# A change to a kernel

A Trainium2 kernel in Tile for eight cores. Each change is traced through the code before it is run; then its result is given, and at the end why.

## The inputs

From the reference program:

~~~python
kernel_name = 'mk_seq_preln_d1_jaxref_r4_f7f46e'
_drawn_inputs = setup_float32
def setup_float32(seed: int=0):
    np.random.seed(seed)
    _w = jnp.asarray
    def _L0_attn_setup():
        import jax, jax.numpy as jnp
        import numpy as np
        B, S, D, N = (16, 512, 256, 16)
        key = jax.random.key(0)
        ks = jax.random.split(key, 8)
        sc = lambda d: 1.0 / np.sqrt(d)
        return {'x': jax.random.normal(ks[0], (B, S, D), jnp.float32), 'WA': jax.random.normal(ks[1], (N, D), jnp.float32) * sc(D), 'WB': jax.random.normal(ks[2], (N, D), jnp.float32) * sc(D), 'WC': jax.random.normal(ks[3], (D, N), jnp.float32) * sc(N), 'WD': jax.random.normal(ks[4], (D, D), jnp.float32) * sc(D), 'bD': jax.random.normal(ks[5], (D,), jnp.float32) * 0.01, 'Wg': jax.random.normal(ks[6], (D, D), jnp.float32) * sc(D), 'bg': jax.random.normal(ks[7], (D,), jnp.float32) * 0.01}
    _L0_attn_in = _L0_attn_setup()
    def _L0_ffn_setup():
        import jax, jax.numpy as jnp
        import numpy as np
        B, S, H = (2, 512, 256)
        E, K, F_EXP, F_SHARED = (16, 2, 128, 256)
        key = jax.random.key(0)
        ks = jax.random.split(key, 9)
        sc = 1.0 / np.sqrt(H)
        scf = 1.0 / np.sqrt(F_EXP)
        scfs = 1.0 / np.sqrt(F_SHARED)
        return {'x': jax.random.normal(ks[0], (B, S, H), dtype=jnp.float32), 'router_w': jax.random.normal(ks[1], (H, E), dtype=jnp.float32) * sc, 'gate_w': jax.random.normal(ks[2], (E, H, F_EXP), dtype=jnp.float32) * sc, 'up_w': jax.random.normal(ks[3], (E, H, F_EXP), dtype=jnp.float32) * sc, 'down_w': jax.random.normal(ks[4], (E, F_EXP, H), dtype=jnp.float32) * scf, 'shared_gate_w': jax.random.normal(ks[5], (H, F_SHARED), dtype=jnp.float32) * sc, 'shared_up_w': jax.random.normal(ks[6], (H, F_SHARED), dtype=jnp.float32) * sc, 'shared_down_w': jax.random.normal(ks[7], (F_SHARED, H), dtype=jnp.float32) * scfs}
    _L0_ffn_in = _L0_ffn_setup()
    _d = {'L0_attn_x': _L0_attn_in['x'], 'L0_attn_WA': _L0_attn_in['WA'], 'L0_attn_WB': _L0_attn_in['WB'], 'L0_attn_WC': _L0_attn_in['WC'], 'L0_attn_WD': _L0_attn_in['WD'], 'L0_attn_bD': _L0_attn_in['bD'], 'L0_attn_Wg': _L0_attn_in['Wg'], 'L0_attn_bg': _L0_attn_in['bg'], 'L0_ffn_router_w': _L0_ffn_in['router_w'], 'L0_ffn_gate_w': _L0_ffn_in['gate_w'], 'L0_ffn_up_w': _L0_ffn_in['up_w'], 'L0_ffn_down_w': _L0_ffn_in['down_w'], 'L0_ffn_shared_gate_w': _L0_ffn_in['shared_gate_w'], 'L0_ffn_shared_up_w': _L0_ffn_in['shared_up_w'], 'L0_ffn_shared_down_w': _L0_ffn_in['shared_down_w']}
    _x0 = _d['L0_attn_x']
    _d['L0_attn_x'] = jax.random.normal(jax.random.fold_in(jax.random.key(0), 1), (16, 512, 256), dtype=_x0.dtype)
    del _x0
    return _d
def setup_float32(seed=0):
    import zlib
    import numpy as np
    out = dict(_drawn_inputs(seed))
    spreads = {}
    factors = {'L0_attn_bD': 7.758, 'L0_attn_bg': 8.0}
    for name, (base, spread) in spreads.items():
        noise = np.random.default_rng([zlib.crc32(name.encode()), seed]).standard_normal(out[name].shape)
        drawn = base * np.exp(spread * noise) if base else spread * noise
        out[name] = jnp.asarray(drawn.astype(out[name].dtype))
    for name, factor in factors.items():
        out[name] = (out[name] * factor).astype(out[name].dtype)
    return out
def setup_inputs():
    return {k: jnp.asarray(v).astype(jnp.bfloat16) for k, v in setup_float32(0).items()}
~~~

## The kernel

This version passes the check below.

~~~python
import concourse.bass as bass
from concourse import mybir
from concourse.libnrt import PhysicalAddress
from concourse.replica_groups import logical_to_physical_core_id, get_dma_mask_from_physical
from concourse.masks import make_identity
BF = mybir.dt.bfloat16
F32 = mybir.dt.float32
I32 = mybir.dt.int32
U32 = mybir.dt.uint32
AF = mybir.ActivationFunctionType
OP = mybir.AluOpType
AX = mybir.AxisListType
ET = mybir.EngineType
E = 16
P = 128
TS = 112
NO = 1024 // (TS + 1)
NT = E + NO
NS = NT * TS
BIG = 8388608.0
def input_shard_spec():
    return {"L0_attn_x": (("core_a", "core_b", "hbm"), None, None)}
def kernel(tc, ins, outs):
    nc = tc.nc
    out = outs[0]
    with (
        tc.sbuf_pool(name="const", bufs=1) as cp,
        tc.sbuf_pool(name="work", bufs=3) as wp,
        tc.sbuf_pool(name="half", bufs=2) as hp,
        tc.sbuf_pool(name="small", bufs=8) as sp,
        tc.sbuf_pool(name="xg", bufs=5) as xp,
    ):
        rx = cp.tile([P, 8, 2, 4, 256], BF, name="rx")
        osb = [cp.tile([P, 4, 256], BF, name=f"osb{h}") for h in range(2)]
        with tc.collective(replica_groups=[list(range(8))], shared_outs=[rx[:]], sems=6) as cc:
            sems = iter(cc.sems)
            def send(pieces):
                sent = [(next(sems), h, slice(j0, j0 + nj)) for h, j0, nj in pieces]
                for arm in tc.SwitchCoreId([ET.Pool], n=128):
                    rank = arm.logical % 8
                    if rank == 0:
                        if sent[0][0] is cc.sems[0]:
                            cc.wait_entry_barrier(synchronizes=[rx[:]])
                    else:
                        dst = PhysicalAddress.from_phys(
                            logical_to_physical_core_id(arm.logical - rank, arm.node_id_4), node_id=arm.node_id_4)
                        mask = get_dma_mask_from_physical(arm.pa.phys, dst.phys)
                        for sem, h, js in sent:
                            cc.remote_dma(rx[:, rank, h, js, :], osb[h][:, js, :], remote_sem=sem,
                                          pid=dst.pnc, routing_id=dst.rid, dma_engine_mask=mask)
                return sent
            def store(sent):
                ov = out[:, :, :].rearrange("(r h) (p j) d -> h r p j d", h=2, p=P)
                for sem, h, js in sent:
                    nc.scalar.dma_start(out=ov[h, 0][:, js, :], in_=osb[h][:, js, :])
                for arm in tc.SwitchCoreId([ET.Pool, ET.SP], n=128):
                    if arm.logical % 8 == 0:
                        inc = 0
                        for r in range(1, 8):
                            src = logical_to_physical_core_id(arm.logical + r, arm.node_id_4)
                            inc += bin(get_dma_mask_from_physical(src, arm.pa.phys)).count("1")
                        for sem, h, js in sent:
                            cc.wait_inc(sem, inc, acquire=[rx[:, :, h, js, :]])
                            nc.sync.dma_start(out=ov[h, 1:8][:, :, js, :].rearrange("r p j d -> p r j d"), in_=rx[:, 1:8, h, js, :])
            with (
                tc.psum_pool(name="psT", bufs=2) as pst,
                tc.psum_pool(name="psM", bufs=4) as psm,
                tc.psum_pool(name="psV", bufs=2) as psv,
            ):
                K(tc, nc, ins, cp, wp, hp, sp, xp, pst, psm, psv, osb, send, store).run()
class K:
    def __init__(self, tc, nc, ins, cp, wp, hp, sp, xp, pst, psm, psv, osb, send, store):
        self.__dict__.update(locals())
    def t(self, shape, dt=BF):
        return self.pst.tile(shape, dt, name="t")
    def m(self, shape, dt=F32):
        return self.psm.tile(shape, dt, name="m")
    def v(self, shape, dt=F32):
        return self.psv.tile(shape, dt, name="v")
    def run(self):
        self.setup()
        self.ln1(0)
        self.zx(0, (0, 1))
        self.scan(0)
        self.ln1(1)
        self.zx(0, (2, 3))
        self.scan(1)
        self.gate(0)
        self.rank(0)
        self.zx(1, range(4))
        self.gate(1)
        self.rank(1)
        self.route(1)
        self.dispatch(1, self.ix)
        self.sel = [slice(e, e + 1) for e in range(E)]
        self.experts([(0, t) for t in range(0, E, 4)])
        self.shared_gu(0)
        self.route(0)
        self.slots(0)
        self.gather(0)
        self.weights(0)
        self.shared_d(0)
        self.slots(1)
        self.weights(1)
        self.experts([(1, t) for t in range(0, E, 4)])
        self.combine(0, (3,))
        self.overflow()
        self.gather(1, (0,))
        s0 = self.send([(0, 0, 2), (0, 2, 2)])
        self.gather(1, (1, 2, 3))
        self.shared_gu(1)
        self.shared_d(1)
        for j in range(4):
            self.combine(1, (j,))
        s2 = self.send([(1, j, 1) for j in range(4)])
        self.store(s0 + s2)
    def setup(self):
        nc, cp, ins = self.nc, self.cp, self.ins
        V = nc.vector
        ident = self.ident = cp.tile([P, P], BF, name="ident")
        make_identity(nc, ident[:])
        mhalf = self.mhalf = cp.tile([P, 4], F32, name="mhalf")
        V.memset(mhalf[:], -0.5)
        warm = cp.tile([P, 512], BF, name="warm")
        V.memset(warm[:], 0.0)
        pwm = self.m([P, 512])
        for i in range(9):
            nc.tensor.matmul(pwm[:], warm[:, 0:128], warm[:], start=True, stop=True)
        wab = cp.tile([48, 256], BF, name="wab")
        V.memset(wab[:], 0.0)
        wb = self.wb = cp.tile([P, 512], BF, name="wb")
        V.memset(wb[:], 0.0)
        wcT = self.wcT = cp.tile([P, 256], BF, name="wcT")
        V.memset(wcT[:], 0.0)
        self.hsx = []
        for b in range(2):
            h = cp.tile([P, 512], BF, name=f"hsx{b}")
            V.memset(h[:], 0.0)
            V.memset(h[0:1, :], 1.0)
            self.hsx.append(h)
        zt = cp.tile([P, 1, 256], BF, name="zt")
        V.memset(zt[:], 0.0)
        dum = cp.tile([1, 1], F32, name="dum")
        nc.scalar.activation(out=dum[:], in_=mhalf[0:1, 0:1], func=AF.Silu)
        ones = self.ones = cp.tile([P, P], BF, name="ones")
        V.memset(ones[:], 1.0)
        tri = self.tri = cp.tile([P, P], BF, name="tri")
        nc.gpsimd.affine_select(out=tri[:], in_=ones[:], pattern=[[1, P]], compare_op=OP.is_gt, fill=0.0,
                                base=0, channel_multiplier=-1)
        ioi = cp.tile([P, 16], I32, name="ioi")
        nc.gpsimd.iota(ioi[:], pattern=[[1, 16]], base=0, channel_multiplier=0)
        iop = cp.tile([P, 1], I32, name="iop")
        nc.gpsimd.iota(iop[:], pattern=[[1, 1]], base=0, channel_multiplier=1)
        self.ioe = cp.tile([P, 16], F32, name="ioe")
        self.late = [V.tensor_copy(out=self.ioe[:], in_=ioi[:])]
        self.iopf = cp.tile([P, 1], F32, name="iopf")
        self.late.append(V.tensor_copy(out=self.iopf[:], in_=iop[:]))
        self.one17 = cp.tile([P, 17], F32, name="one17")
        V.memset(self.one17[:], 1.0)
        self.dse = cp.tile([P, 16], F32, name="dse")
        V.tensor_scalar(out=self.dse[:], in0=self.ioe[:], scalar1=-float(TS), scalar2=float((E - 1) * TS), op0=OP.mult, op1=OP.add)
        self.off = cp.tile([P, 16], BF, name="off")
        V.memset(self.off[:], -(TS + 1) / 2.0 / P)
        io4i = cp.tile([P, 4 * TS], I32, name="io4i")
        nc.gpsimd.iota(io4i[:], pattern=[[1, TS], [0, 4]], base=1, channel_multiplier=0)
        self.io4 = cp.tile([P, 1, TS, 4], BF, name="io4")
        self.late.append(V.tensor_copy(out=self.io4[:, 0].rearrange("p s e -> p (s e)"), in_=io4i[:]))
        self.tq = []
        for b in range(2):
            tq = cp.tile([P, 17], F32, name=f"tq{b}")
            V.memset(tq[:, 0:1], 0.0)
            self.tq.append(tq)
        x = ins["L0_attn_x"]
        xt = self.xt = [cp.tile([P, 4, 256], BF, name=f"xt{b}") for b in range(2)]
        wgd = cp.tile([P, 4, 256], BF, name="wgd")
        wc = cp.tile([P, 2, 16], BF, name="wc")
        rw = self.rw = cp.tile([P, 2, 16], BF, name="rw")
        gw = self.gw = cp.tile([P, 2, E, 128], BF, name="gw")
        uw = self.uw = cp.tile([P, 2, E, 128], BF, name="uw")
        dw = self.dw = cp.tile([P, E, 256], BF, name="dw")
        sgw = self.sgw = cp.tile([P, 2, 2, 128], BF, name="sgw")
        suw = self.suw = cp.tile([P, 2, 2, 128], BF, name="suw")
        sdw = self.sdw = cp.tile([P, 2, 256], BF, name="sdw")
        S, A = nc.sync.dma_start, nc.scalar.dma_start
        for q in range(2):
            S(out=xt[0][:, 2 * q:2 * q + 2, :], in_=x[0].rearrange("(p j) d -> p j d", p=P)[:, 2 * q:2 * q + 2, :])
        S(out=xt[1][:], in_=x[1].rearrange("(p j) d -> p j d", p=P))
        A(out=wab[0:16, :], in_=ins["L0_attn_WA"][:, :])
        A(out=wab[32:48, :], in_=ins["L0_attn_WB"][:, :])
        A(out=wgd[:, 0:2, :], in_=ins["L0_attn_Wg"].rearrange("(c p) d -> p c d", p=P))
        S(out=wgd[:, 2:4, :], in_=ins["L0_attn_WD"].rearrange("(c p) d -> p c d", p=P))
        S(out=wc[:], in_=ins["L0_attn_WC"].rearrange("(c p) n -> p c n", p=P))
        S(out=wb[0:1, 0:256], in_=ins["L0_attn_bg"].rearrange("(a d) -> a d", a=1))
        S(out=wb[0:1, 256:512], in_=ins["L0_attn_bD"].rearrange("(a d) -> a d", a=1))
        S(out=rw[:], in_=ins["L0_ffn_router_w"].rearrange("(c p) e -> p c e", p=P))
        self.xs, self.ys = [], []
        for b in range(2):
            xs = nc.dram_tensor(f"xs{b}", [NS, 256], BF)
            self.xs.append(xs)
            self.ys.append(nc.dram_tensor(f"ys{b}", [NS, 256], BF))
        S(out=sgw[:], in_=ins["L0_ffn_shared_gate_w"].rearrange("(c p) (e f) -> p c e f", p=P, f=128))
        S(out=suw[:], in_=ins["L0_ffn_shared_up_w"].rearrange("(c p) (e f) -> p c e f", p=P, f=128))
        S(out=sdw[:], in_=ins["L0_ffn_shared_down_w"].rearrange("(e p) h -> p e h", p=P))
        for b in range(2):
            S(out=self.ys[b][E * TS:NS, :].rearrange("(p a) d -> p a d", p=TS), in_=zt[0:TS].broadcast_to([TS, NO, 256]))
            n0 = 0 if b else E
            S(out=self.xs[b][n0 * TS:NS, :].rearrange("(p a) d -> p a d", p=TS), in_=zt[0:TS].broadcast_to([TS, NT - n0, 256]))
        for c in range(2):
            S(out=gw[:, c], in_=ins["L0_ffn_gate_w"].rearrange("e (c p) f -> c p e f", p=P)[c])
            S(out=uw[:, c], in_=ins["L0_ffn_up_w"].rearrange("e (c p) f -> c p e f", p=P)[c])
        S(out=dw[:], in_=ins["L0_ffn_down_w"].rearrange("e p h -> p e h"))
        wabT = self.wabT = cp.tile([P, 2, 48], BF, name="wabT")
        wgdT = self.wgdT = cp.tile([P, 2, 512], BF, name="wgdT")
        pa = self.m([P, 2, 48], BF)
        for k in range(2):
            nc.tensor.transpose(pa[:, k, :], wab[:, k * 128:(k + 1) * 128], ident[0:48, 0:48])
        self.late2 = [V.tensor_copy(out=wabT[:], in_=pa[:])]
        for k in range(2):
            pw = self.m([P, 512], BF)
            for q in range(4):
                nc.tensor.transpose(pw[:, q * 128:(q + 1) * 128], wgd[:, q, k * 128:(k + 1) * 128], ident[:])
            if k == 0:
                nc.scalar.copy(out=wgdT[:, k, :], in_=pw[:])
            else:
                self.late2.append(V.tensor_copy(out=wgdT[:, k, :], in_=pw[:]))
        pc = self.m([16, 256], BF)
        for q in range(2):
            nc.tensor.transpose(pc[:, q * 128:(q + 1) * 128], wc[:, q, :], ident[:])
        nc.scalar.copy(out=wcT[32:48, :], in_=pc[:])
        nc.scalar.mul(out=wb[32:48, 256:512], in_=pc[:], mul=-1.0)
        pr = self.m([P, 16])
        for k in range(2):
            nc.tensor.matmul(pr[:], self.ones[:], rw[:, k, :], start=(k == 0), stop=(k == 1))
        self.rwm = cp.tile([P, 16], BF, name="rwm")
        nc.scalar.mul(out=self.rwm[:], in_=pr[:], mul=-1.0 / 256)
        self.x1 = [cp.tile([P, 4, 256], F32, name=f"x1_{b}") for b in range(2)]
        self.xn2 = [cp.tile([P, 4, 256], BF, name=f"xn2_{b}") for b in range(2)]
        self.x2T = [cp.tile([P, 2, 512], BF, name=f"x2T{b}") for b in range(2)]
        self.idx, self.c12, self.emap, self.inc, self.lg, self.m8, self.xT, self.fin, self.novt = ([None] * 2 for _ in range(9))
        self.sh = [[cp.tile([P, 512], BF, name=f"sh{b}{e}") for e in range(2)] for b in range(2)]
        self.mx = [cp.tile([P, 2, 4], F32, name=f"mx{b}") for b in range(2)]
        self.rs2 = [cp.tile([P, 4, 1], F32, name=f"rs2_{b}") for b in range(2)]
        self.x1T = [cp.tile([P, 2, 512], BF, name=f"x1T{b}") for b in range(2)]
        self.xg, self.st, self.ps = {}, {}, {}
        self.zps, self.last_ab, self.pows = [[], []], None, []
        self.scans, self.tms, self.xns, self.xna, self.x2l, self.ranks = [], [], [], [], [], [None, None]
        self.yg2 = cp.tile([P, 8, 256], BF, name="yg2")
        self.yg = [cp.tile([P, 8, 256], BF, name=f"yg{b}") for b in range(2)]
    def stats(self, src, js):
        nc, sp = self.nc, self.sp
        n = len(js)
        st = sp.tile([P, n, 6], F32, name="st")
        mv = sp.tile([P, n, 2], F32, name="mv")
        rs = sp.tile([P, n], F32, name="rs")
        ve = sp.tile([P, n], F32, name="ve")
        for i, j in enumerate(js):
            nc.vector.bn_stats(out=st[:, i, :], in_=src[:, j, :])
            nc.vector.bn_aggr(out=mv[:, i, :], in_=st[:, i, :])
        self.ve = nc.vector.tensor_scalar(out=ve[:], in0=mv[:, :, 1], scalar1=1e-5, scalar2=None, op0=OP.add)
        i = nc.gpsimd.tensor_tensor(out=rs[:], in0=ve[:], in1=self.mhalf[:, 0:n], op=OP.pow)
        self.pows.append(i)
        return mv, rs
    def after(self, inst, prev, reason):
        self.tc.add_manual_dep(inst.ins, prev.ins.name,
                               mybir.DependencyInfo(mybir.DependencyClass.NoSync, mybir.DependencyReason.DATA), reason=reason)
    def ln1(self, b):
        nc, wp, hp = self.nc, self.wp, self.hp
        V = nc.vector
        xt = self.xt[b]
        xn = hp.tile([P, 4, 256], BF, name="xn")
        xT = self.xT[b] = hp.tile([P, 2, 128, 4], BF, name="xT")
        for js in ((0, 1), (2, 3)):
            mv, rs = self.stats(xt, js)
            nc.gpsimd.tensor_scalar(out=self.mx[b][:, 0, js[0]:js[0] + 2], in0=mv[:, :, 0], scalar1=1.0, scalar2=None, op0=OP.mult)
            nc.gpsimd.tensor_scalar(out=self.mx[b][:, 1, js[0]:js[0] + 2], in0=mv[:, :, 0], scalar1=-1.0, scalar2=None, op0=OP.mult)
            for i, j in enumerate(js):
                n = V.tensor_scalar(out=xn[:, j, :], in0=xt[:, j, :], scalar1=mv[:, i, 0:1], scalar2=rs[:, i:i + 1],
                                op0=OP.subtract, op1=OP.mult)
                if b == 1 and js[0]:
                    self.after(n, self.scans[0], "the first half goes first")
                if b == 0 and j == 1:
                    for o in self.late2:
                        self.after(o, n, "the rows go first")
                if b == 0 and j == 3:
                    for o in self.late:
                        self.after(o, n, "the rows go first")
                pt = self.t([P, 2, 128])
                for k in range(2):
                    nc.tensor.transpose(pt[:, k, :], xn[:, j, k * 128:(k + 1) * 128], self.ident[:])
                nc.scalar.copy(out=xT[:, :, :, j], in_=pt[:])
    def zx(self, b, js):
        nc, xT = self.nc, self.xT[b]
        for j in js:
            zp = self.m([P, 512])
            self.zps[b].append(zp)
            i = nc.tensor.matmul(zp[:], xT[:, 0, :, j], self.wgdT[:, 0, :], start=True, stop=False)
            if self.last_ab is not None:
                self.after(i, self.last_ab, "the scan waits for those")
            nc.tensor.matmul(zp[:], xT[:, 1, :, j], self.wgdT[:, 1, :], start=False, stop=False)
    def scan(self, b):
        nc, wp = self.nc, self.wp
        V = nc.vector
        hsx, xT = self.hsx[b], self.xT[b]
        pab = self.t([48, 512], F32)
        xTf = xT[:].rearrange("p k t j -> p k (t j)")
        for k in range(2):
            last = nc.tensor.matmul(pab[:], self.wabT[:, k, :], xTf[:, k, :], start=(k == 0), stop=(k == 1))
        a_sb = wp.tile([48, 512], F32, name="a_sb")
        nc.scalar.activation(out=a_sb[32:48, :], in_=pab[0:16, :], func=AF.Tanh)
        i = V.tensor_tensor_scan(out=hsx[32:48, :], data0=a_sb[32:48, :], data1=pab[32:48, :], initial=0.0,
                             op0=OP.mult, op1=OP.add)
        self.last_ab = last
        self.scans.append(i)
    def gate(self, b):
        nc, wp, sp = self.nc, self.wp, self.sp
        V = nc.vector
        xt, hsx, xT = self.xt[b], self.hsx[b], self.xT[b]
        hv = hsx[:].rearrange("p (t j) -> p t j", j=4)
        zps = self.zps[b]
        x1, xn2 = self.x1[b], self.xn2[b]
        x1v = self.x1T[b][:].rearrange("p k (j t) -> p k j t", j=4)
        for js in ((0, 1), (2, 3)):
            for j in js:
                vp = self.v([P, 256])
                zp = zps[j]
                nc.tensor.matmul(vp[:], self.ident[:], xt[:, j, :], start=True, stop=False)
                nc.tensor.matmul(zp[:], hv[:, :, j], self.wb[:], start=False, stop=True)
                nc.tensor.matmul(vp[:], hv[:, :, j], self.wcT[:], start=False, stop=True)
                th = wp.tile([P, 256], F32, name="th")
                nc.scalar.activation(out=th[:], in_=zp[:, 0:256], func=AF.Tanh, scale=0.5)
                tm = wp.tile([P, 256], F32, name="tm")
                i = V.scalar_tensor_tensor(out=tm[:], in0=th[:], scalar=1.0, in1=zp[:, 256:512], op0=OP.subtract, op1=OP.mult)
                self.tms.append(i)
                if b == 1:
                    self.after(i, self.xns[0], "the first half goes first")
                V.scalar_tensor_tensor(out=x1[:, j, :], in0=tm[:], scalar=-0.5, in1=vp[:], op0=OP.mult, op1=OP.add)
                xb = wp.tile([P, 256], BF, name="xb")
                if j % 2:
                    last = V.tensor_scalar(out=xb[:], in0=x1[:, j, :], scalar1=self.mx[b][:, 0, j:j + 1], scalar2=None, op0=OP.subtract)
                else:
                    nc.scalar.activation(out=xb[:], in_=x1[:, j, :], func=AF.Identity, bias=self.mx[b][:, 1, j:j + 1])
                pt = self.t([P, 2, 128])
                for k in range(2):
                    nc.tensor.transpose(pt[:, k, :], xb[:, k * 128:(k + 1) * 128], self.ident[:])
                x2l = nc.scalar.copy(out=x1v[:, :, j, :], in_=pt[:])
            mv, rs = self.stats(x1, js)
            if b == 0 and js[0] == 0:
                self.after(self.scans[1], self.ve, "the first half goes first")
            nm = sp.tile([P, 1], F32, name="nm")
            V.scalar_tensor_tensor(out=nm[:], in0=mv[:, 0, 0:1], scalar=-1.0, in1=rs[:, 0:1], op0=OP.mult, op1=OP.mult)
            nc.gpsimd.tensor_scalar(out=self.rs2[b][:, js[0]:js[0] + 2, 0], in0=rs[:], scalar1=1.0, scalar2=None, op0=OP.mult)
            for i, j in enumerate(js):
                if i == 0:
                    xna = nc.scalar.activation(out=xn2[:, j, :], in_=x1[:, j, :], func=AF.Identity, scale=rs[:, 0:1], bias=nm[:])
                    self.after(xna, x2l, "the router goes first")
                else:
                    nc.gpsimd.tensor_scalar(out=xn2[:, j, :], in0=x1[:, j, :], scalar1=mv[:, i, 0:1], scalar2=rs[:, i:i + 1],
                                            op0=OP.subtract, op1=OP.mult)
        self.xns.append(last)
        self.xna.append(xna)
        self.x2l.append(x2l)
    def x2t(self, b):
        nc = self.nc
        x2v = self.x2T[b][:].rearrange("p k (j t) -> p k j t", j=4)
        for j in range(4):
            pt = self.t([P, 2, 128])
            for k in range(2):
                nc.tensor.transpose(pt[:, k, :], self.xn2[b][:, j, k * 128:(k + 1) * 128], self.ident[:])
            nc.scalar.copy(out=x2v[:, :, j, :], in_=pt[:])
    def rank(self, b):
        nc, wp, hp = self.nc, self.wp, self.hp
        V = nc.vector
        x1v = self.x1T[b][:].rearrange("p k (j t) -> p k j t", j=4)
        lp = self.t([P, 4, 16], F32)
        for j in range(4):
            for k in range(2):
                nc.tensor.matmul(lp[:, j, :], x1v[:, k, j, :], self.rw[:, k, :], start=(k == 0), stop=False, skip_group_check=True)
                self.logit = nc.tensor.matmul(lp[:, j, :], x1v[:, k, j, :], self.rwm[:], start=False, stop=(k == 1), skip_group_check=True)
        lg = self.lg[b] = hp.tile([P, 4, 17], F32, name="lg")
        m8 = self.m8[b] = hp.tile([P, 4, 8], F32, name="m8")
        i8 = hp.tile([P, 4, 8], U32, name="i8")
        for j in range(4):
            V.max(out=m8[:, j, :], in_=lp[:, j, :])
            V.max_index(out=i8[:, j, :], in_max=m8[:, j, :], in_values=lp[:, j, :])
        i = nc.scalar.copy(out=lg[:, :, 0:16], in_=lp[:])
        if b == 1:
            self.after(self.xna[1], i, "the router goes first")
        ef = hp.tile([P, 8, 1], F32, name="ef")
        V.tensor_copy(out=ef[:, :, 0].rearrange("p (k j) -> p k j", k=2), in_=i8[:, :, 0:2].rearrange("p j k -> p k j"))
        mk = hp.tile([P, 8, 16], BF, name="mk")
        self.mki = V.tensor_tensor(out=mk[:], in0=ef[:].broadcast_to([P, 8, 16]),
                        in1=self.ioe[:].rearrange("p (o e) -> p o e", o=1).broadcast_to([P, 8, 16]), op=OP.is_equal)
        cu = self.t([P, 80], F32)
        nc.tensor.matmul(cu[:, 64:80], self.ones[:], self.off[:], start=True, stop=False, skip_group_check=True)
        for c in range(8):
            nc.tensor.matmul(cu[:, 64:80], self.ones[:], mk[:, c, :], start=False, stop=(c == 7), skip_group_check=True)
        cr = self.t([P, 64], F32)
        for k in range(2):
            mkf = mk[:, 4 * k:4 * k + 4, :].rearrange("p j e -> p (j e)")
            nc.tensor.matmul(cr[:], self.tri[:], mkf, start=(k == 0), stop=False, skip_group_check=True)
            for s in range(1, 4):
                i = nc.tensor.matmul(cr[:, 16 * s:64], self.ones[:], mkf[:, 0:64 - 16 * s], start=False, stop=(k == 1 and s == 3),
                                 skip_group_check=True)
        self.ranked = i
        self.ranks[b] = cu, cr, ef, mk
        if b == 0:
            sel = wp.tile([P, 64], BF, name="sel")
            mkv = mk[:].rearrange("p (k j) e -> p k (j e)", k=2)
            V.tensor_tensor(out=sel[:], in0=mkv[:, 0], in1=mkv[:, 1], op=OP.add)
            self.sl = hp.tile([P, 4, 1, 16], BF, name="sl")
            V.scalar_tensor_tensor(out=self.sl[:, :, 0, :], in0=cr[:].rearrange("p (j e) -> p j e", j=4), scalar=1.0,
                                   in1=sel[:].rearrange("p (j e) -> p j e", j=4), op0=OP.add, op1=OP.mult)
            cus, crs = hp.tile([P, 80], F32, name="cus"), hp.tile([P, 64], F32, name="crs")
            nc.scalar.copy(out=cus[:, 64:80], in_=cu[:, 64:80])
            nc.scalar.copy(out=crs[:], in_=cr[:])
            self.ranks[b] = cus, crs, ef, mk
    def route(self, b):
        nc, wp, hp = self.nc, self.wp, self.hp
        V = nc.vector
        cu, cr, ef, mk = self.ranks[b]
        crv = cr[:].rearrange("p (o j e) -> p o j e", o=1, j=4)
        mkv = mk[:].rearrange("p (k j) e -> p k j e", k=2)
        mp = wp.tile([P, 2, 4, 16], F32, name="mp")
        i = V.tensor_tensor(out=mp[:], in0=mkv, in1=crv.broadcast_to([P, 2, 4, 16]), op=OP.mult)
        if b == 0:
            self.after(i, self.lasto, "not urgent")
        pf = wp.tile([P, 8], F32, name="pf")
        V.tensor_reduce(out=pf[:], in_=mp[:].rearrange("p k j e -> p (k j) e"), axis=AX.X, op=OP.add)
        ps = self.ps[b] = hp.tile([P, 8], F32, name="ps")
        V.scalar_tensor_tensor(out=ps[:], in0=ef[:, :, 0], scalar=float(TS), in1=pf[:], op0=OP.mult, op1=OP.add)
        if b == 1:
            ix = self.ix = hp.tile([P, 8], U32, name="ix")
            ov = wp.tile([P, 8], F32, name="ov")
            V.tensor_scalar(out=ov[:], in0=pf[:], scalar1=float(TS), scalar2=4096.0, op0=OP.is_ge, op1=OP.mult)
            self.fin[1] = V.tensor_tensor(out=ix[:], in0=ps[:], in1=ov[:], op=OP.add)
            cus, crs = hp.tile([P, 80], F32, name="cus"), hp.tile([P, 64], F32, name="crs")
            nc.scalar.copy(out=cus[:, 64:80], in_=cu[:, 64:80])
            nc.scalar.copy(out=crs[:], in_=cr[:])
            self.ranks[b] = cus, crs, ef, mk
    def slots(self, b):
        nc, wp, hp = self.nc, self.wp, self.hp
        V = nc.vector
        cu, cr, ef, mk = self.ranks[b]
        tq = self.tq[b]
        i = V.tensor_scalar(out=tq[:, 1:17], in0=cu[:, 64:80], scalar1=1.0 / TS, scalar2=BIG, op0=OP.mult, op1=OP.add)
        self.after(i, self.lasto, "not urgent")
        V.tensor_scalar(out=tq[:, 1:17], in0=tq[:, 1:17], scalar1=-BIG, scalar2=0.0, op0=OP.add, op1=OP.max)
        inc = hp.tile([P, 17], F32, name="inc")
        V.tensor_tensor_scan(out=inc[:], data0=self.one17[:], data1=tq[:], initial=0.0, op0=OP.mult, op1=OP.add)
        dl = wp.tile([P, 1, 16], F32, name="dl")
        V.scalar_tensor_tensor(out=dl[:, 0, :], in0=inc[:, 0:16], scalar=float(TS), in1=self.dse[:], op0=OP.mult, op1=OP.add)
        pm = wp.tile([P, 1, 4, 16], F32, name="pm")
        V.scalar_tensor_tensor(out=pm[:, 0], in0=cr[:].rearrange("p (j e) -> p j e", j=4), scalar=float(TS),
                               in1=dl[:].broadcast_to([P, 4, 16]), op0=OP.is_ge, op1=OP.mult)
        mp = wp.tile([P, 2, 4, 16], F32, name="mp")
        V.tensor_tensor(out=mp[:], in0=mk[:].rearrange("p (k j) e -> p k j e", k=2), in1=pm[:].broadcast_to([P, 2, 4, 16]), op=OP.mult)
        pf = wp.tile([P, 8], F32, name="pf")
        V.tensor_reduce(out=pf[:], in_=mp[:].rearrange("p k j e -> p (k j) e"), axis=AX.X, op=OP.add)
        idx = self.idx[b] = hp.tile([P, 8], U32, name="idx")
        V.tensor_tensor(out=idx[:], in0=self.ps[b][:], in1=pf[:], op=OP.add)
        self.inc[b] = inc
    def dispatch(self, b, idx):
        nc = self.nc
        for c in range(8):
            j = c % 4
            i = nc.gpsimd.indirect_dma_start(out=self.xs[b][:, :], out_offset=bass.IndirectOffsetOnAxis(ap=idx[:, c:c + 1], axis=0),
                                             in_=self.xn2[b][:, j, :], in_offset=None, bounds_check=NS - 1, oob_is_err=False)
            self.tc.declare_no_dep(i.ins, group=f"dispatch{b}", reason="each token's slots are its own")
            self.tc.add_to_no_dep_group(f"dispatch{b}", i.ins)
    def weights(self, b):
        nc, wp, hp = self.nc, self.wp, self.hp
        V = nc.vector
        inc, lg, m8 = self.inc[b], self.lg[b], self.m8[b]
        if b == 1:
            nv = self.nov = hp.tile([1, 1], I32, name="nv")
            i = V.tensor_tensor(out=nv[:], in0=self.inc[0][0:1, 16:17], in1=inc[0:1, 16:17], op=OP.add)
            self.after(i, self.lasto, "not urgent")
        i = V.tensor_copy(out=lg[:, :, 16:17], in_=m8[:, :, 1:2])
        self.after(i, self.lasto, "not urgent")
        t0 = wp.tile([P, 4, 17], F32, name="t0")
        V.tensor_tensor(out=t0[:], in0=m8[:, :, 0:1].broadcast_to([P, 4, 17]), in1=lg[:], op=OP.subtract)
        V.tensor_tensor(out=t0[:], in0=t0[:], in1=self.rs2[b][:].broadcast_to([P, 4, 17]), op=OP.mult)
        nc.scalar.activation(out=t0[:], in_=t0[:], func=AF.Tanh, scale=0.5)
        V.tensor_scalar(out=t0[:], in0=t0[:], scalar1=1.0, scalar2=None, op0=OP.add)
        V.reciprocal(out=t0[:], in_=t0[:])
        V.tensor_scalar(out=t0[:], in0=t0[:], scalar1=2.0, scalar2=-1.0, op0=OP.mult, op1=OP.add)
        c12 = self.c12[b] = hp.tile([P, 2, 4], F32, name="c12")
        sm = wp.tile([P, 4], F32, name="sm")
        V.tensor_reduce(out=sm[:], in_=t0[:, :, 0:16], axis=AX.X, op=OP.add)
        V.reciprocal(out=c12[:, 0, :], in_=sm[:])
        V.tensor_tensor(out=c12[:, 1, :], in0=t0[:, :, 16], in1=c12[:, 0, :], op=OP.mult)
    def emaps(self):
        nc, wp, hp = self.nc, self.wp, self.hp
        V = nc.vector
        for b in range(2):
            le = wp.tile([1, 16, E - 1], F32, name="le")
            V.tensor_tensor(out=le[:], in0=self.inc[b][0:1, 1:E].rearrange("p (o e) -> p o e", o=1).broadcast_to([1, 16, E - 1]),
                            in1=self.ioe[0:1, :].rearrange("p (t o) -> p t o", o=1).broadcast_to([1, 16, E - 1]), op=OP.is_le)
            el = wp.tile([1, 16], F32, name="el")
            V.tensor_reduce(out=el[:], in_=le[:], axis=AX.X, op=OP.add)
            em = self.emap[b] = hp.tile([1, 16], I32, name="em")
            V.tensor_copy(out=em[:], in_=el[:])
    def shared_gu(self, b):
        nc, wp = self.nc, self.wp
        x2T = self.x2T[b]
        for e in range(2):
            gp, up = self.m([P, 512]), self.m([P, 512])
            for k in range(2):
                nc.tensor.matmul(gp[:], self.sgw[:, k, e, :], x2T[:, k, :], start=(k == 0), stop=(k == 1))
            for k in range(2):
                nc.tensor.matmul(up[:], self.suw[:, k, e, :], x2T[:, k, :], start=(k == 0), stop=(k == 1))
            sg = wp.tile([P, 512], BF, name="sgs")
            nc.scalar.activation(out=sg[:], in_=gp[:], func=AF.Silu)
            nc.vector.tensor_tensor(out=self.sh[b][e][:], in0=sg[:], in1=up[:], op=OP.mult)
    def shared_d(self, b):
        nc = self.nc
        for q in range(2):
            ys = self.v([P, 2, 256])
            for e in range(2):
                for i in range(2):
                    j = 2 * q + i
                    nc.tensor.matmul(ys[:, i, :], self.sh[b][e][:, j * 128:(j + 1) * 128], self.sdw[:, e, :],
                                     start=(e == 0 and i == 0), stop=(e == 1 and i == 1), skip_group_check=True)
            x1v = self.x1[b][:, 2 * q:2 * q + 2, :]
            nc.vector.tensor_tensor(out=x1v, in0=ys[:], in1=x1v, op=OP.add)
    def overflow(self):
        nc = self.nc
        nov = nc.values_load(self.nov[0:1, 0:1], engines=[ET.PE, ET.Activation, ET.DVE, ET.SP, ET.Pool], min_val=0, max_val=2 * NO,
                             skip_runtime_bounds_check_because="a count of tiles that 2 * NO bounds")
        with self.tc.If(nov > 0):
            self.emaps()
            for b in range(2):
                _, es = nc.values_load_multi_w_load_instructions(
                    self.emap[b][0:1, 0:NO], engines=[ET.PE], min_val=0, max_val=E - 1,
                    skip_runtime_bounds_check_because="a count of experts, clamped to E - 1 when written")
                self.sel = [None] * E + [bass.ds(r, 1) for r in es]
                self.dispatch(b, self.idx[b])
                self.load(b, range(E, NT, 4))
                self.experts([(b, t) for t in range(E, NT, 4)])
            self.yg[0] = self.yg2
            self.gather(0)
            self.combine(0, range(4))
    def load(self, b, tiles):
        xv = self.xs[b][:, :].rearrange("(t p) d -> p t d", p=TS)
        for t0 in tiles:
            n = min(4, NT - t0)
            xg = self.xp.tile([P, 4, 256], BF, name="xg")
            i = self.nc.sync.dma_start(out=xg[0:TS, 0:n, :], in_=xv[:, t0:t0 + n, :])
            if t0 < E:
                self.after(i, self.lasts, "the slots' rows come late")
                self.lasts = i
            self.xg[b, t0] = xg
    def experts(self, groups):
        n = len(groups)
        for i in range(n + 2):
            if i < n:
                self.ex_t(*groups[i])
            if 1 <= i <= n:
                self.ex_gu(*groups[i - 1])
            if i >= 2:
                self.ex_d(*groups[i - 2])
                b, t = groups[i - 2]
                if (b, t) == (0, 0):
                    self.x2t(0)
                if (b, t) == (1, 4):
                    self.x2t(1)
                if b == 1 and t in (0, 4, 8):
                    self.combine(0, (t // 4,), self.lasty)
                for b, t in {(0, 4): ((1, 0), (1, 4)), (0, 8): ((1, 8),), (0, 12): ((1, 12),)}.get(groups[i - 2], ()):
                    self.load(b, (t,))
    def ex_t(self, b, t0):
        nc, wp = self.nc, self.wp
        n = min(4, NT - t0)
        if b == 0 and t0 < E:
            return self.ex_o(t0)
        xg = self.xg[b, t0]
        pt = self.t([P, 2, 4, 128])
        for q in range(n):
            for k in range(2):
                nc.tensor.transpose(pt[:, k, q, 0:TS], xg[0:TS, q, k * 128:(k + 1) * 128], self.ident[0:TS, 0:TS])
        xsT = self.xsT = wp.tile([P, 2, 4, 128], BF, name="xsT")
        nc.scalar.copy(out=xsT[:, 0, 0:n, 0:TS], in_=pt[:, 0, 0:n, 0:TS])
        (nc.scalar.copy if b == 1 and t0 < E else nc.vector.tensor_copy)(out=xsT[:, 1, 0:n, 0:TS], in_=pt[:, 1, 0:n, 0:TS])
        self.st[b, t0] = xsT
    def ex_o(self, e0):
        nc, wp = self.nc, self.wp
        oh = wp.tile([P, 4, TS, 4], BF, name="oh")
        first = nc.vector.tensor_tensor(out=oh[:], in0=self.sl[:, :, :, e0:e0 + 4].broadcast_to([P, 4, TS, 4]),
                                in1=self.io4[:].broadcast_to([P, 4, TS, 4]), op=OP.is_equal)
        self.lasto = first
        self.after(first, self.fin[1] if e0 > 4 else self.mki if e0 else self.xns[1], "the second half is waited for")
        xsT = wp.tile([P, 2, 4, 128], BF, name="xsT")
        for k in range(2):
            pt = self.v([P, TS, 4])
            for j in range(4):
                i = nc.tensor.matmul(pt[:].rearrange("p s e -> p (s e)"), self.xn2[0][:, j, k * 128:(k + 1) * 128],
                                 oh[:, j].rearrange("p s e -> p (s e)"), start=(j == 0), stop=(j == 3))
                if e0 == 0 and j == 0:
                    self.after(i, self.logit, "the second half is waited for")
            (nc.vector.tensor_copy if k and e0 else nc.scalar.copy)(out=xsT[:, k, :, 0:TS], in_=pt[:].rearrange("p s e -> p e s"))
        self.st[0, e0] = xsT
    def ex_gu(self, b, t0):
        nc, wp, sel = self.nc, self.wp, self.sel
        n = min(4, NT - t0)
        xsT = self.st[b, t0]
        gp, up = self.m([P, 4, 128]), self.m([P, 4, 128])
        for w, o in ((self.gw, gp), (self.uw, up)):
            for q in range(n):
                for k in range(2):
                    nc.tensor.matmul(o[:, q, 0:TS], w[:, k, sel[t0 + q], :], xsT[:, k, q, 0:TS], start=(k == 0), stop=(k == 1))
        sg = wp.tile([P, 4, 128], BF, name="sg")
        nc.scalar.activation(out=sg[:, 0:n, 0:TS], in_=gp[:, 0:n, 0:TS], func=AF.Silu)
        h = wp.tile([P, 4, 128], BF, name="h")
        nc.vector.tensor_tensor(out=h[:, 0:n, 0:TS], in0=sg[:, 0:n, 0:TS], in1=up[:, 0:n, 0:TS], op=OP.mult)
        self.st[b, t0] = h
    def ex_d(self, b, t0):
        nc, wp, sel = self.nc, self.wp, self.sel
        n = min(4, NT - t0)
        h = self.st[b, t0]
        yv = self.ys[b][:, :].rearrange("(t p) d -> p t d", p=TS)
        yo = self.xp.tile([P, 4, 256], BF, name="yo")
        for q in range(0, n, 2):
            m = min(2, n - q)
            yp = (self.t if b == 0 and t0 < E else self.v)([P, 2, 256], F32)
            for i in range(m):
                nc.tensor.matmul(yp[0:TS, i, :], h[:, q + i, 0:TS], self.dw[:, sel[t0 + q + i], :], start=True, stop=True)
            if q:
                self.lasty = nc.vector.tensor_copy(out=yo[0:TS, q:q + m, :], in_=yp[0:TS, 0:m])
            else:
                nc.scalar.copy(out=yo[0:TS, q:q + m, :], in_=yp[0:TS, 0:m])
        i = nc.sync.dma_start(out=yv[:, t0:t0 + n, :], in_=yo[0:TS, 0:n, :])
        if t0 < E:
            if (b, t0) != (0, 0):
                self.after(i, self.lasts, "the slots' rows come late")
            self.lasts = i
    def gather(self, b, js=range(4)):
        nc = self.nc
        for j in js:
            for k in range(2):
                c = 4 * k + j
                nc.gpsimd.indirect_dma_start(out=self.yg[b][:, c, :], out_offset=None, in_=self.ys[b][:, :],
                                             in_offset=bass.IndirectOffsetOnAxis(ap=self.idx[b][:, c:c + 1], axis=0))
    def combine(self, b, js, prev=None):
        nc, wp = self.nc, self.wp
        for j in js:
            ac = wp.tile([P, 256], F32, name="ac")
            i = nc.vector.scalar_tensor_tensor(out=ac[:], in0=self.yg[b][:, j, :], scalar=self.c12[b][:, 0, j:j + 1],
                                           in1=self.x1[b][:, j, :], op0=OP.mult, op1=OP.add)
            if prev is not None:
                self.after(i, prev, "not urgent")
            if j:
                self.after(i, self.lastc, "in this order")
            self.lastc = nc.vector.scalar_tensor_tensor(out=self.osb[b][:, j, :], in0=self.yg[b][:, 4 + j, :],
                                           scalar=self.c12[b][:, 1, j:j + 1], in1=ac[:], op0=OP.mult, op1=OP.add)
~~~

## The check

Each version is built for the chip and then run in the instruction-level simulator with its race detector on. The run must end, and the outputs must be finite and agree with the reference within bounds. A version can fail by a data race, a semaphore race, a deadlock, NaN or inf, wrong values, a read of memory that it has not written, or a refusal by the build. The simulator fills memory that was never written with NaN and refuses most reads of bytes that still belong to an earlier tile. Tile gives a tile its slot at its first write; tiles of one tag take their slots in the order in which the code first writes them, while other ready work may be reordered; a deadlock over slots is found when the kernel is built. The race detector takes semaphore waits and drains, with what follows from them, as order. Queue order serves between TensorE's matmuls and transposes, except in the row-tile case below; on another engine it does not order a compute instruction's write after an earlier compute instruction's read, whatever the distance. It also counts as data races, when nothing orders them, two engines on one PSUM bank and 32-partition quadrant, reads included; two matmuls from different row tiles of one tiling mode into one bank and quadrant; and two Pool instructions in which different Q7 cores both read or both write the same 16 partitions, the cores being counted from each operand's start partition. A wait on an engine's compute instruction covers its earlier compute instructions. Most reads of SBUF or PSUM bytes last written under another tensor's name are refused, padding included.

## Change 1, to the kernel above

~~~diff
--- before.py
+++ after.py
@@ -91,23 +91,20 @@
         self.gate(1)
         self.rank(1)
         self.route(1)
-        self.dispatch(1, self.ix)
+        self.dispatch(1)
         self.sel = [slice(e, e + 1) for e in range(E)]
         self.experts([(0, t) for t in range(0, E, 4)])
         self.shared_gu(0)
         self.route(0)
-        self.slots(0)
+        self.shared_d(0)
+        self.overflow()
         self.gather(0)
         self.weights(0)
-        self.shared_d(0)
-        self.slots(1)
         self.weights(1)
         self.experts([(1, t) for t in range(0, E, 4)])
         self.combine(0, (3,))
-        self.overflow()
-        self.gather(1, (0,))
         s0 = self.send([(0, 0, 2), (0, 2, 2)])
-        self.gather(1, (1, 2, 3))
+        self.gather(1)
         self.shared_gu(1)
         self.shared_d(1)
         for j in range(4):
@@ -244,7 +241,7 @@
         self.xg, self.st, self.ps = {}, {}, {}
         self.zps, self.last_ab, self.pows = [[], []], None, []
         self.scans, self.tms, self.xns, self.xna, self.x2l, self.ranks = [], [], [], [], [], [None, None]
-        self.yg2 = cp.tile([P, 8, 256], BF, name="yg2")
+        self.cus = cp.tile([P, 2, 16], F32, name="cus")
         self.yg = [cp.tile([P, 8, 256], BF, name=f"yg{b}") for b in range(2)]
     def stats(self, src, js):
         nc, sp = self.nc, self.sp
@@ -410,10 +407,10 @@
             self.sl = hp.tile([P, 4, 1, 16], BF, name="sl")
             V.scalar_tensor_tensor(out=self.sl[:, :, 0, :], in0=cr[:].rearrange("p (j e) -> p j e", j=4), scalar=1.0,
                                    in1=sel[:].rearrange("p (j e) -> p j e", j=4), op0=OP.add, op1=OP.mult)
-            cus, crs = hp.tile([P, 80], F32, name="cus"), hp.tile([P, 64], F32, name="crs")
-            nc.scalar.copy(out=cus[:, 64:80], in_=cu[:, 64:80])
+            crs = hp.tile([P, 64], F32, name="crs")
+            nc.scalar.copy(out=self.cus[:, b, :], in_=cu[:, 64:80])
             nc.scalar.copy(out=crs[:], in_=cr[:])
-            self.ranks[b] = cus, crs, ef, mk
+            self.ranks[b] = None, crs, ef, mk
     def route(self, b):
         nc, wp, hp = self.nc, self.wp, self.hp
         V = nc.vector
@@ -426,24 +423,23 @@
             self.after(i, self.lasto, "not urgent")
         pf = wp.tile([P, 8], F32, name="pf")
         V.tensor_reduce(out=pf[:], in_=mp[:].rearrange("p k j e -> p (k j) e"), axis=AX.X, op=OP.add)
-        ps = self.ps[b] = hp.tile([P, 8], F32, name="ps")
+        ix = self.idx[b] = hp.tile([P, 8], U32, name="ix")
+        ps = self.ps[b] = hp.tile([P, 8], F32, name="ps") if b else ix
         V.scalar_tensor_tensor(out=ps[:], in0=ef[:, :, 0], scalar=float(TS), in1=pf[:], op0=OP.mult, op1=OP.add)
         if b == 1:
-            ix = self.ix = hp.tile([P, 8], U32, name="ix")
             ov = wp.tile([P, 8], F32, name="ov")
             V.tensor_scalar(out=ov[:], in0=pf[:], scalar1=float(TS), scalar2=4096.0, op0=OP.is_ge, op1=OP.mult)
             self.fin[1] = V.tensor_tensor(out=ix[:], in0=ps[:], in1=ov[:], op=OP.add)
-            cus, crs = hp.tile([P, 80], F32, name="cus"), hp.tile([P, 64], F32, name="crs")
-            nc.scalar.copy(out=cus[:, 64:80], in_=cu[:, 64:80])
+            crs = hp.tile([P, 64], F32, name="crs")
+            nc.scalar.copy(out=self.cus[:, b, :], in_=cu[:, 64:80])
             nc.scalar.copy(out=crs[:], in_=cr[:])
-            self.ranks[b] = cus, crs, ef, mk
+            self.ranks[b] = None, crs, ef, mk
     def slots(self, b):
         nc, wp, hp = self.nc, self.wp, self.hp
         V = nc.vector
-        cu, cr, ef, mk = self.ranks[b]
+        _, cr, ef, mk = self.ranks[b]
         tq = self.tq[b]
-        i = V.tensor_scalar(out=tq[:, 1:17], in0=cu[:, 64:80], scalar1=1.0 / TS, scalar2=BIG, op0=OP.mult, op1=OP.add)
-        self.after(i, self.lasto, "not urgent")
+        V.tensor_scalar(out=tq[:, 1:17], in0=self.cus[:, b, :], scalar1=1.0 / TS, scalar2=BIG, op0=OP.mult, op1=OP.add)
         V.tensor_scalar(out=tq[:, 1:17], in0=tq[:, 1:17], scalar1=-BIG, scalar2=0.0, op0=OP.add, op1=OP.max)
         inc = hp.tile([P, 17], F32, name="inc")
         V.tensor_tensor_scan(out=inc[:], data0=self.one17[:], data1=tq[:], initial=0.0, op0=OP.mult, op1=OP.add)
@@ -456,11 +452,10 @@
         V.tensor_tensor(out=mp[:], in0=mk[:].rearrange("p (k j) e -> p k j e", k=2), in1=pm[:].broadcast_to([P, 2, 4, 16]), op=OP.mult)
         pf = wp.tile([P, 8], F32, name="pf")
         V.tensor_reduce(out=pf[:], in_=mp[:].rearrange("p k j e -> p (k j) e"), axis=AX.X, op=OP.add)
-        idx = self.idx[b] = hp.tile([P, 8], U32, name="idx")
-        V.tensor_tensor(out=idx[:], in0=self.ps[b][:], in1=pf[:], op=OP.add)
+        V.tensor_tensor(out=self.idx[b][:], in0=self.ps[b][:], in1=pf[:], op=OP.add)
         self.inc[b] = inc
-    def dispatch(self, b, idx):
-        nc = self.nc
+    def dispatch(self, b):
+        nc, idx = self.nc, self.idx[b]
         for c in range(8):
             j = c % 4
             i = nc.gpsimd.indirect_dma_start(out=self.xs[b][:, :], out_offset=bass.IndirectOffsetOnAxis(ap=idx[:, c:c + 1], axis=0),
@@ -471,10 +466,6 @@
         nc, wp, hp = self.nc, self.wp, self.hp
         V = nc.vector
         inc, lg, m8 = self.inc[b], self.lg[b], self.m8[b]
-        if b == 1:
-            nv = self.nov = hp.tile([1, 1], I32, name="nv")
-            i = V.tensor_tensor(out=nv[:], in0=self.inc[0][0:1, 16:17], in1=inc[0:1, 16:17], op=OP.add)
-            self.after(i, self.lasto, "not urgent")
         i = V.tensor_copy(out=lg[:, :, 16:17], in_=m8[:, :, 1:2])
         self.after(i, self.lasto, "not urgent")
         t0 = wp.tile([P, 4, 17], F32, name="t0")
@@ -524,27 +515,31 @@
             x1v = self.x1[b][:, 2 * q:2 * q + 2, :]
             nc.vector.tensor_tensor(out=x1v, in0=ys[:], in1=x1v, op=OP.add)
     def overflow(self):
-        nc = self.nc
-        nov = nc.values_load(self.nov[0:1, 0:1], engines=[ET.PE, ET.Activation, ET.DVE, ET.SP, ET.Pool], min_val=0, max_val=2 * NO,
-                             skip_runtime_bounds_check_because="a count of tiles that 2 * NO bounds")
-        with self.tc.If(nov > 0):
+        nc, wp = self.nc, self.wp
+        mc, nv = wp.tile([1, 1], F32, name="mc"), wp.tile([1, 1], I32, name="nv")
+        i = nc.vector.tensor_reduce(out=mc[:], in_=self.cus[0:1].rearrange("p b e -> p (b e)"), axis=AX.X, op=OP.max)
+        self.after(i, self.lasto, "not urgent")
+        nc.vector.tensor_scalar(out=nv[:], in0=mc[:], scalar1=(TS + 1) / 2.0, scalar2=None, op0=OP.add)
+        most = nc.values_load(nv[0:1, 0:1], engines=[ET.PE, ET.Activation, ET.DVE, ET.SP, ET.Pool], min_val=0, max_val=512,
+                              skip_runtime_bounds_check_because="a count of a half's 512 tokens")
+        with self.tc.If(most > TS):
+            for b in range(2):
+                self.slots(b)
             self.emaps()
             for b in range(2):
                 _, es = nc.values_load_multi_w_load_instructions(
                     self.emap[b][0:1, 0:NO], engines=[ET.PE], min_val=0, max_val=E - 1,
-                    skip_runtime_bounds_check_because="a count of experts, clamped to E - 1 when written")
+                    skip_runtime_bounds_check_because="a count of 15 experts at most")
                 self.sel = [None] * E + [bass.ds(r, 1) for r in es]
-                self.dispatch(b, self.idx[b])
+                self.dispatch(b)
                 self.load(b, range(E, NT, 4))
                 self.experts([(b, t) for t in range(E, NT, 4)])
-            self.yg[0] = self.yg2
-            self.gather(0)
-            self.combine(0, range(4))
+            self.sel = [slice(e, e + 1) for e in range(E)]
     def load(self, b, tiles):
         xv = self.xs[b][:, :].rearrange("(t p) d -> p t d", p=TS)
         for t0 in tiles:
             n = min(4, NT - t0)
-            xg = self.xp.tile([P, 4, 256], BF, name="xg")
+            xg = self.xp.tile([P, 4, 256], BF, name="xg" if t0 < E else "xgo")
             i = self.nc.sync.dma_start(out=xg[0:TS, 0:n, :], in_=xv[:, t0:t0 + n, :])
             if t0 < E:
                 self.after(i, self.lasts, "the slots' rows come late")
~~~

### Trace

1. The hunks, in order.
- `run`: `dispatch(1)` loses its index argument. `slots(0)` and `slots(1)` leave the straight line. `shared_d(0)` and `overflow()` now come before `gather(0)`, and `gather(1)` becomes one call after the first `send`.
- `setup`: const `yg2` goes; const `cus` [128,2,16] F32 comes.
- `rank(0)` and `route(1)`: PSUM `cu` is copied into `self.cus[:, b, :]`, and `ranks[b]` begins with None.
- `route`: `idx[b]` is the U32 `ix`; for b=0, `ps` is `ix` itself.
- `slots`: reads `self.cus`, writes `self.idx[b]` in place.
- `dispatch` and `weights`: index from `self.idx`; `nov` goes.
- `overflow`: condition from the largest count; both `slots` calls inside the If; the second gather and combine go.
- `load`: overflow tiles get tag `xgo` in pool `xg` (bufs=5).

2. Is the new condition equal to the old? `off` is -113/2/128 = -113/256, exact in bf16. The ones matmul sums 128 of them to -56.5, so `cu` holds count - 56.5. The maximum plus `(TS + 1) / 2.0` = 56.5 returns an exact integer count. The old extra-tile number rounded (count - 56.5)/112: count 112 gives 0.4955, hence 0; count 113 gives 0.504, hence 1. `most > TS` is true from 113, the same border. One expert gets at most 512 tokens of a half, since a token's two picks differ, so `max_val=512` holds.

3. Who writes `self.cus` before the reduce over `self.cus[0:1]`? `rank(0)` writes slice 0 and `route(1)` writes slice 1, both before `overflow()` in the code and both under this name. The shapes match: [P,16] from `cu[:, 64:80]`. `route(1)` still takes its PSUM `cu` from `rank(1)`, which stores `cu, cr, ef, mk` for b=1. `route(0)` unpacks None as `cu` and never touches it. Closed.

4. Is `idx` right when the If is skipped? No expert exceeds 112, so ranks are 0..111. For b=0 the row is `ef*112 + pf`, at most 1791, written straight to U32 from exact floats. `experts` writes tiles 0..15 of `ys[0]`, rows 0..1791, before `gather(0)`. For b=1 `ov` is 0 and `ix` equals `ps`. The old `dl` term was 0 below rank 112, so the rows agree.

5. Is `idx` right when the If is taken? `slots(b)` adds the same `pf` as before to `self.ps[b]`. For b=1 `ps[1]` is a separate F32 tile, without the 4096 mark. For b=0 `ps[0]` is `ix`, so the add reads and writes the same U32 elements in the same places. A U32 input beside an F32 input is new; the Trainium skill says the Vector engine computes in FP32 and converts integer operands, exact below 2^24. No displaced overlap exists. Values stay below NS = 25*112 = 2800.

6. Does the in-place write meet earlier readers? `dispatch(1)` reads `idx[1]` in eight indirect DMAs before the If, and `slots(1)` writes it on VectorE. These are tracked tile accesses, so the write waits for the reads. `gather(0)` and `gather(1)` come after the If and read the later value.

7. Two dispatches of b=1 share `group=f"dispatch{b}"`, which drops their mutual edge. Can the second write the same rows of `xs[1]` with nothing between? The loads (1,0), (1,4), (1,8), (1,12) are issued inside `experts` of b=0, thus before the If. Their `xv[:, t0:t0 + n, :]` covers all 16 tiles. Each waits for the first dispatch's rows, and the second dispatch must wait for those reads. First-dispatch rows past the bound (4096 and up against 2799) are dropped. First dispatch, load, second dispatch is a chain of DMA completions. Closed.

8. Slots: four `xg` tiles of b=1 are live through the If, with their readers after it. Six overflow loads under tag `xg` would find one free slot, but they carry `xgo`. First trips: b=0 loads 16, 20, 24 into three slots and `experts` reads them; b=1 loads 16 and 20 into the other two, and 24 takes the slot released by (0,16). The last tile group has n = min(4, 25-24) = 1. `yo` has five slots, each released by its own store. Nothing inside waits on anything after the If.

9. Other tiles across the If: `crs`, `mk`, `lg`, `m8` hold two of two `hp` slots, and no third of those tags follows. `inc` and `em` are two each inside. `ix` has two tiles, b=1 then b=0, in two slots. The `wp` tags `mp` and `pf` see four tiles over three slots, with the earlier ones consumed. No PSUM tile stays live: `cu` and `cr` are copied out, and `shared_d(0)` has finished with `ys`.

10. Space. Const: `rx` 32768, three expert weight arrays 24576, the rest 58248, in all 115592. Work: 16680 × 3 = 50040. Half: 5524 × 2 = 11048. Small, padded to 32 bytes: 192 × 8 = 1536. `xg`, `xgo`, `yo`: 2048 × 3 × 5 = 30720. The sum is 208936; padding elsewhere adds about 216 + 264 + 88 = 568, giving 209504. The Trainium skill's SBUF page gives about 208 KiB = 212992 usable. About 3.4 KiB remains; the removed 4096 of `yg2` helps here.

11. Do Python-held instructions leak from the If? `ex_d` sets `self.lasty` inside it. The next use is `combine(0, (t // 4,), self.lasty)` after `ex_d(1, 0)`, which resets it outside at q=2. `lasts` changes only for `t0 < E`. `lastc` is no longer set inside. `self.sel` is restored to slices at the end of the body, so `experts` of b=1 reads experts 0..15. The edge from the reduce to `lasto` points backwards, on VectorE for both.

12. Data through the moved order: `gather(0)` follows the overflow stores into `ys[0]`, so one gather serves both cases and `yg2` is not needed. `combine(0, ...)` reads `yg[0]`, `c12[0]` and `x1[0]`, all written earlier. `weights` still reads `self.inc[b]`, set while the If is traced, but uses none of its bytes. `ys[1]` overflow tiles are stored in the If, tiles 0..15 by `experts` later, and `gather(1)` follows both. `send` of half 0 ahead of `gather(1)` needs only `osb[0]`.

13. No failure came out of the steps. The riskiest accesses are the second write of `xs[1]` by `dispatch(1)`, closed by the loads issued in `experts` of b=0, and the five `xgo` slots, which leave only about 3.4 KiB. The forecast is that the version builds and gives the right values on either branch.

Verdict before the run: it passes the check (chance of passing: 82 in 100).

### Result

The version passed the check.

## Why change 1 passed

A near version deadlocked:

~~~text
concourse.bass_interp.DeadlockException: Deadlock detected!
Tile xg_1063 (needed by I-981, BassTileConditionalBlock from kernel.py::525) is waiting for a slot of tag 'xg' (without tag= or offset=, a tile's tag is its name) of pool 'xg' (bufs=5); only 4 of that tag's slots are held (by xg_884, xg_886, xg_920, xg_932), but this control-flow block can't start until as many are free as its body uses.
If the tiles on a line above must be live at the same time, raise bufs= for their tag or give some of them another tag.
Core 0, ins I-1338, InstDMACopy from kernel.py::636 deadlocked waiting for instruction I-1177, InstDMACopy from kernel.py::626 to complete in instruction I-1338
[cut]
~~~

From that version to this one:

~~~diff
--- before.py
+++ after.py
@@ -540,5 +540,5 @@
         for t0 in tiles:
             n = min(4, NT - t0)
-            xg = self.xp.tile([P, 4, 256], BF, name="xg")
+            xg = self.xp.tile([P, 4, 256], BF, name="xg" if t0 < E else "xgo")
             i = self.nc.sync.dma_start(out=xg[0:TS, 0:n, :], in_=xv[:, t0:t0 + n, :])
             if t0 < E:
~~~

The place nearest to breaking is pool `xg` around the If. `overflow()` now runs before `self.experts([(1, t) for t in range(0, E, 4)])`, while the loads (1, 0), (1, 4), (1, 8), (1, 12) were already issued inside `experts` of b=0. Their tiles are read only after the If, so four of the five slots of tag `xg` stay held across it.

The near version let the overflow loads share that tag. Its message states the deciding rule: "this control-flow block can't start until as many are free as its body uses". The body loads six tiles, three for each half, so it can use all five slots. Only one was free, and the four holders (those four loads, since the code makes no other `xg` tile ahead of the block; the message lists `xg_884`, `xg_886`, `xg_920`, `xg_932`) are released by readers behind the block.

`name="xg" if t0 < E else "xgo"` gives the body five slots of its own, held by nothing before or after the If. In the earlier kernel `overflow()` came after `experts` of b=1, which had read those tiles, so one tag sufficed. The rule comes from the message and the lifetimes from the code. Such a deadlock over slots is found when the kernel is built.

On a chip. No chip run of this version is shown, and a pass in the simulator leaves that open.

The trace in hindsight. The forecast was right. Step 8 decided it: four `xg` tiles live through the If, one slot left, six overflow loads moved to `xgo`. It did not state that the block waits until as many `xg` slots are free as its body uses; the message supplies that. Recounted: NT = 25, rows up to 1791 without overflow, count 113 as the border, and 209504 of about 212,800 bytes, which leaves about 3,300. The pass settles the doubt over space, and shows that the build accepts the in-place U32 add; that add runs only inside the If. Whether the simulated inputs took the If is not shown, so the overflow branch's values and the order of its `idx` accesses rest on steps 5, 6, 7 and 12. No step leaned on left-out lines.

To carry over. When a conditional block is moved ahead of the readers of tiles loaded earlier, count for each tag of which its body makes new tiles the slots still held across it by other tiles: the block needs as many free (at most `bufs`) as those new tiles use, at once, or the new tiles need a tag of their own.
